# A change to a kernel

A Trainium2 kernel in raw Bass. Each change is traced through the code before it is run; then its result is given, and at the end why.

## The inputs

From the reference program:

~~~python
kernel_name = 'mk_conv_preact_d4_conv_nhwc64_99d737'
~~~

The reference program's inputs, by name, type and shape:

~~~text
x: float32 [4, 128, 64, 64]
L0_conv_W_in: float32 [256, 64]
L0_conv_conv_w: float32 [128, 4]
L0_conv_conv_b: float32 [128]
L0_conv_W_x: float32 [36, 128]
L0_conv_W_dt: float32 [128, 4]
L0_conv_b_dt: float32 [128]
L0_conv_A_log: float32 [128, 16]
L0_conv_Dp: float32 [128]
L0_conv_W_out: float32 [64, 128]
L1_conv_W_in: float32 [256, 64]
L1_conv_conv_w: float32 [128, 4]
L1_conv_conv_b: float32 [128]
L1_conv_W_x: float32 [36, 128]
L1_conv_W_dt: float32 [128, 4]
L1_conv_b_dt: float32 [128]
L1_conv_A_log: float32 [128, 16]
L1_conv_Dp: float32 [128]
L1_conv_W_out: float32 [64, 128]
L2_conv_conv_w: float32 [16, 128]
L2_conv_W1: float32 [3456, 3456]
L2_conv_b1: float32 [3456]
L2_conv_W2: float32 [3456, 3328]
L2_conv_b2: float32 [3328]
L2_conv_out_w: float32 [128, 13]
~~~

## The kernel

This version passes the check below. Parts that the changes do not touch are left out, as marked.

~~~python
import concourse.bass as bass
from concourse import mybir
from contextlib import ExitStack
fp32 = mybir.dt.float32
fp32r = mybir.dt.float32r
fp16 = mybir.dt.float16
bf16 = mybir.dt.bfloat16
ALU = mybir.AluOpType
ACT = mybir.ActivationFunctionType
AX = mybir.AxisListType
EXP_LN_TABLES = "natural_log_exp_and_others"
P = 128
B, T, N, F = 4, 128, 64, 64
PIX = N * F
G = F // 2
D = 128
S = 16
R = 4
TAPS = 4
BANK = 512
def wait(eng, sem, value):
    if isinstance(value, int) and value <= 0:
        return
    eng.wait_ge(sem, value)
# ... lines 25 to 32 left out
    def sb(self, name, shape, dt=fp32):
        return self.stack.enter_context(self.nc.sbuf_tensor(f"{self.tag}_{name}", shape, dt))
    def ps(self, name, shape, dt=fp32):
        return self.stack.enter_context(self.nc.psum_tensor(f"{self.tag}_{name}", shape, dt))
# ... lines 37 to 48 left out
            def _(sp):
                for s in self.taken:
                    sp.sem_clear(s)
        return self.stack.__exit__(*e)
def group_norm_stats(nc, sem, tag, X, C, scale_g, bias_g):
    with Memory(nc, tag) as m:
# ... lines 55 to 71 left out
        with nc.Block() as block:
# ... lines 73 to 108 left out
            def _(pe):
                pe.wait_ge(s_chain, 1)
                nc.tensor.matmul(mean_ps[:, 0:B * G], C["mean_of_pairs"][:, :], pair_sum[:, :],
                                 start=True, stop=True).then_inc(s_mean, 1)
                pe.wait_ge(s_chain, 6)
                nc.tensor.matmul(var_ps[:, 0:B * G], C["mean_of_sums"][:, :], spread[:, :],
                                 start=True, stop=True).then_inc(s_var, 1)
            @block.scalar
            def _(act):
                act.wait_ge(s_chain, 7)
                nc.scalar.activation(root[:, :], var[:, :], ACT.Sqrt).then_inc(s_root, 1)
def mamba_weights(nc, sem, tag, W, C, M):
    with Memory(nc, tag + "w") as m:
# ... lines 122 to 131 left out
        z_ps = m.ps("z_ps", [P, BANK])
        x_ps = m.ps("x_ps", [P, BANK])
# ... lines 134 to 138 left out
        s_turn = sem(f"{tag}_weights_transposed")
# ... lines 140 to 142 left out
        with nc.Block() as block:
            @block.sync
            def _(sp):
# ... lines 146 to 156 left out
            def _(act):
                act.wait_ge(s_load, 9 * 16)
                nc.scalar.activation(M["A"][:, :], M["A"][:, :], ACT.Exp).then_inc(s_exp, 1)
            @block.vector
            def _(dve):
                dve.wait_ge(s_load, 9 * 16)
                for k in range(TAPS):
                    back = TAPS - 1 - k
                    nc.vector.tensor_scalar(taps[:, back // 2, back % 2, :], w_in[:, 0, :], cw[:, k:k + 1], None,
                                            ALU.mult).then_inc(s_taps, 1)
                nc.vector.tensor_copy(taps[:, 2, 0, :], w_in[:, 1, :]).then_inc(s_taps, 1)
                nc.vector.tensor_scalar(M["neg_conv_b"][:, :], M["conv_b"][:, :], -1.0, None, ALU.mult)
                nc.vector.tensor_scalar(M["diag_Dp"][:, :], C["ident"][:, :], dp[:, 0:1], None, ALU.mult)
                dve.wait_ge(s_exp, 1)
                nc.vector.tensor_scalar(M["A"][:, :], M["A"][:, :], -1.0, None, ALU.mult)
# ... lines 172 to 180 stand in the diff
            @block.tensor
            def _(pe):
                pe.wait_ge(s_load, 9 * 16)
                pe.wait_ge(s_taps, TAPS + 1)
                ident = C["ident"]
                for k in range(2):
                    last = nc.tensor.transpose(tap_ps[:, k * D:(k + 1) * D],
                                               taps[:, k, :, :].rearrange("p c f -> p (c f)"), ident[:, :])
                last.then_inc(s_turn, 1)
                nc.tensor.transpose(z_ps[0:F, 0:D], taps[:, 2, 0, :], ident[:, :]).then_inc(s_turn, 1)
                nc.tensor.transpose(x_ps[:, 0:R + 2 * S], wx[:, :],
                                    ident[0:R + 2 * S, 0:R + 2 * S]).then_inc(s_turn, 1)
# ... lines 193 to 196 left out
def mamba_norm(nc, sem, tag, scale_g, bias_g, C, scale_c, bias_c):
    with Memory(nc, tag + "n") as m:
        rows = m.sb("rows", [1, 2, B, 2, F])
# ... lines 200 to 202 left out
        with nc.Block() as block:
            @block.vector
            def _(dve):
# ... lines 206 to 216 left out
            def _(pe):
                pe.wait_ge(s_rows, 8)
                for k in range(2):
                    for b in range(B):
                        nc.tensor.matmul(cols[:, k * B + b:k * B + b + 1],
                                         rows[0:1, k, b, :, :].rearrange("p c f -> p (c f)"),
                                         C["one"][0:1, 0:1], start=True, stop=True).then_inc(s_cols, 1)
CHUNK_N = 8
CHUNKS = B * N // CHUNK_N
# ... lines 226 to 543 stand in the diff
        def behind(c, par, s, lag):
# ... lines 545 to 557 stand in the diff
            act_unit(act, c, par, s)
            if prep:
# ... lines 560 to 607 stand in the diff
                for k in range(S):
                    act_prep(act, 0, 0, k)
                run(act, act_both)
            @block.vector
            def _(dve):
# ... lines 613 to 623 stand in the diff
                nc.gpsimd.memset(zero[:, :], 0.0).then_inc(s_edge, 1)
                for slot in range(DECAYS):
                    nc.gpsimd.memset(decay[:, slot, :].rearrange("p (q t) -> p q t", t=T)[:, :, 0:1],
                                     0.0).then_inc(s_zero, 1)
# ... lines 628 to 634 stand in the diff
ROWS = GRID * GRID * B
TOP = L // 10
OC = P // 10 + 1
HID = TOP * P + L
KT = HID // P
OUT = L * OC
WCOLS = 4 * BANK
WSLOTS = 4
ROWS_PER_BANK = 16
def top_blocks(nc, sem, tag, X, C, W, scale_g, bias_g):
    with Memory(nc, tag) as m:
# ... lines 646 to 659 left out
        xt = m.sb("xt", [P, 4, 2, P])
# ... lines 661 to 682 left out
        with Memory(nc, tag + "a") as a:
# ... lines 684 to 696 left out
            s_turn = sem(f"{tag}_choice_turned")
            s_pick = sem(f"{tag}_picker_ready")
            s_xt = sem(f"{tag}_block_turned")
# ... lines 700 to 703 left out
                def _(sp):
                    sp.dma_start(conv_w, W["conv_w"]).then_inc(s_load, 16)
                    sp.dma_start(out_w, W["out_w"]).then_inc(s_load, 16)
                    for i in range(WSLOTS):
                        load_tile(sp, i)
                @block.gpsimd
                def _(pool):
                    nc.gpsimd.memset(shift, 0.0).then_inc(s_clear, 1)
# ... lines 712 to 931 left out
    kept = {2: nc.dram_tensor(f"{tag}_kept2", (P, B * n2), fp32, kind="Internal").ap(),
            4: nc.dram_tensor(f"{tag}_kept4", (P, B * n4), fp32, kind="Internal").ap()}
# ... lines 934 to 937 left out
        for scale, n in ((4, n4), (2, n2)):
# ... lines 939 to 943 left out
        move(nc, sem, tag + "back", [(result[k][:, :, :].rearrange("p b n -> p (b n)"), kept[k]) for k in (2, 4)])
        for scale in (2, 4):
# ... lines 946 to 950 left out
        def _(sp):
            for dst, src in pairs:
                sp.dma_start(dst, src).then_inc(s, 16)
            sp.wait_ge(s, 16 * len(pairs))
def average(nc, sem, tag, X, pooled, scale_g, bias_g):
    with Memory(nc, tag + "v") as m:
        pair = m.sb("pair", [P, N * G])
# ... lines 958 to 985 left out
def attention(nc, sem, tag, C, n, small, full, small_out):
    W = min(BANK, n)
    NB = n // W
# ... lines 989 to 994 left out
    with Memory(nc, tag) as m:
# ... lines 996 to 1005 left out
        ident = m.sb("ident16", [P, P], fp16)
# ... lines 1007 to 1021 left out
        s_one = sem(f"{tag}_ones_set")
# ... lines 1023 to 1044 left out
        s_out = sem(f"{tag}_normalised")
        s_x = sem(f"{tag}_x_updated")
# ... lines 1047 to 1087 left out
            nc.tensor.transpose(t_ps[0:MT, 0:P], row_max[:, :], C["ident"][:, :]).then_inc(s_rt, 1)
# ... lines 1089 to 1147 left out
        def pe_sum(pe, block, par):
            wait(pe, s_log, block)
            if adders:
                wait(pe, s_add, (block + 1) * ADDS)
            for k in range(2):
                src = acc[k][:, par, :] if adders else e[:, k, :]
                last = nc.tensor.matmul(sum_ps[:, 0:W], ones[:, :], src, start=(k == 0), stop=(k == 1))
            last.then_inc(s_sum, 1)
# ... lines 1156 to 1207 left out
        SUM_AT, INVERSE_AT, OUT_AT, UPDATE_AT = 4, 5, 6, 7
# ... lines 1209 to 1249 left out
        with nc.Block() as block_:
            @block_.sync
            def _(sp):
                for b in range(B):
                    sp_close(sp, b)
# ... lines 1255 to 1270 left out
            def _(act):
                act.preload_act_table_set(EXP_LN_TABLES)
                act_close(act, 0)
                for b in range(B):
                    blocks(act, act_block, b)
                    act_inverse(act, (b + 1) * NB - 1, PAR)
                    if b + 1 < B:
                        act_close(act, b + 1)
            @block_.vector
            def _(dve):
                nc.vector.memset(ones[:, :], 1.0).then_inc(s_one, 1)
                nc.vector.memset(ones_row[:, :], 1.0).then_inc(s_one, 1)
                nc.vector.tensor_copy(ident[:, :], C["ident"][:, :]).then_inc(s_one, 1)
# ... lines 1284 to 1297 left out
            def _(pool):
                for b in range(B):
                    blocks(pool, pool_block, b)
                    pool_out(pool, b, NB - 1, (b + 1) * NB - 1, PAR)
def enlarge(nc, sem, tag, X, small, scale):
    w = N // scale
    half = scale // 2
    far = [(half - k - 0.5) / scale for k in range(half)]
    with Memory(nc, tag) as m:
        part = m.sb("part", [P, N * w])
# ... lines 1308 to 1310 left out
        with nc.Block() as block:
            @block.vector
            def _(dve):
# ... lines 1314 to 1327 left out
                for b in range(B):
                    src = small[:, b, :].rearrange("p (h w) -> p h w", w=w)
                    stretch(src, tall[:, :].rearrange("p (h s w) -> p h s w", s=scale, w=w),
                            part[:, 0:w * w].rearrange("p (h w) -> p h w", w=w))
                    stretch(tall[:, :].rearrange("p (h w) -> p w h", w=w),
                            wide[:, :].rearrange("p (h w s) -> p w s h", w=w, s=scale),
                            part[:, :].rearrange("p (h w) -> p w h", w=w))
                    xb = X[:, b * PIX:(b + 1) * PIX]
                    done(nc.vector.tensor_tensor(xb, xb, wide[:, :], ALU.add))
                    dve.wait_ge(s_step, n_step[0])
def constants(nc, sem, C, x, X):
# ... lines 1339 to 1369 stand in the diff
        @block.sync
        def _(sp):
            for b in range(B):
                sp.dma_start(out[b].rearrange("t n f -> t (n f)"), X[:, b * PIX:(b + 1) * PIX]).then_inc(s, 16)
            sp.wait_ge(s, B * 16)
def program(nc, ins, out):
    stack = ExitStack()
    with stack:
        def sem(name):
            return stack.enter_context(nc.semaphore(name))
        def sb(name, shape, dt=fp32):
            return stack.enter_context(nc.sbuf_tensor(name, shape, dt))
        X = sb("X", [P, B * PIX])
        C = {"ident": sb("ident", [P, P]), "mean_of_pairs": sb("mean_of_pairs", [P, P]),
             "mean_of_sums": sb("mean_of_sums", [P, P]), "one": sb("one", [P, P])}
# ... lines 1385 to 1397 stand in the diff
                    scale_c = lm.sb("scale_c", [P, CHUNKS])
                    bias_c = lm.sb("bias_c", [P, CHUNKS])
                    W = {k: ins[f"L{layer}_conv_{k}"] for k in
                         ("W_in", "conv_w", "conv_b", "W_x", "W_dt", "b_dt", "A_log", "Dp", "W_out")}
                    mamba_weights(nc, sem_l, tag, W, C, M)
                    group_norm_stats(nc, sem_l, tag + "g", X, C, scale_g, bias_g)
                    mamba_norm(nc, sem_l, tag, scale_g, bias_g, C, scale_c, bias_c)
                    mamba_layer(nc, sem_l, tag, X, C, M, scale_c, bias_c)
        group_norm_stats(nc, sem, "l2g", X, C, scale_g, bias_g)
        top_blocks(nc, sem, "l2", X, C, {k: ins[f"L2_conv_{k}"] for k in
                   ("conv_w", "W1", "b1", "W2", "b2", "out_w")}, scale_g, bias_g)
        group_norm_stats(nc, sem, "l3g", X, C, scale_g, bias_g)
# ... lines 1410 to 1424 left out
~~~

## The check

Each version is built for the chip and then run in the instruction-level simulator with its race detector on. The run must end, and the outputs must be finite and agree with the reference within bounds. A version can fail by a data race, a semaphore race, a deadlock, NaN or inf, wrong values, a read of memory that it has not written, or a refusal by the build. The simulator fills memory that was never written with NaN and refuses most reads of bytes that still belong to an earlier tile.

## Change 1, to the kernel above

~~~diff
--- before.py
+++ after.py
@@ -172,9 +172,11 @@
                 dve.wait_ge(s_turn, 5)
                 nc.vector.tensor_copy(wdt_t[:, :], dt_ps[0:R, 0:D]).then_inc(s_wdt, 1)
                 nc.vector.tensor_copy(M["w_u"][:, :], tap_ps[:, 0:2 * D])
-                nc.vector.tensor_copy(M["w_z"][:, :], z_ps[0:F, 0:D])
+                nc.vector.tensor_copy(M["w_z"][0:F, :], z_ps[0:F, 0:D])
+                nc.vector.memset(M["w_z"][F:P, :], 0.0)
                 for part in range(4):
-                    nc.vector.tensor_copy(M["w_bc"][:, part * 2 * S:(part + 1) * 2 * S], x_ps[:, R:R + 2 * S])
+                    nc.vector.tensor_copy(M["w_bc"][:, part * 2 * S:part * 2 * S + S], x_ps[:, R + part // 2 * S:R + part // 2 * S + S])
+                    nc.vector.tensor_copy(M["w_bc"][:, part * 2 * S + S:(part + 1) * 2 * S], x_ps[:, R:R + S])
                 nc.vector.tensor_copy(M["w_out"][:, :], out_ps[:, 0:F])
                 dve.wait_ge(s_fused, 1)
                 nc.vector.tensor_copy(M["w_dt"][:, :], f_ps[:, 0:D])
@@ -226,318 +228,275 @@
 COLS = CHUNK_N * F
 HALF = CHUNK_N // 2 * T
 TOK = 2 * HALF
-PARTS = 4 * 2 * S
-PREP_PE = ["turn"] + [f"{k}{h}" for h in range(2) for k in ("u", "z", "dt", "bc")]
-SHIFT = 5
+BLOCK = 2 * S
 LAG = 3
-DECAYS, DRIVES, STATES, C_ROWS, PRODUCTS = 2, 2, 2, 4, 4
-OUT_AT, ADD_AT = 12, 14
-PAIRED = (3, 15)
+PAIRS, DECAYS, STATES, C_ROWS = 2, 4, 4, 4
+C_AT = 2 * BLOCK
+GATE_AT, OUT_AT, ADD_AT = 2, 14, 15
+LOAD_AT, C_WRITE_AT = 8, 11
 def mamba_layer(nc, sem, tag, X, C, M, scale_c, bias_c):
+    c_dram = nc.dram_tensor(f"{tag}_c_rows", (2, S, TOK), fp32, kind="Internal").ap()
     with Memory(nc, tag) as m:
         xs = m.sb("xs", [P, CHUNK_N, 2, F])
-        xt = m.sb("xt", [P, 2, HALF])
-        zero = m.sb("zero", [P, CHUNK_N // 2])
-        u = m.sb("u", [P, 2, TOK])
+        xt = m.sb("xt", [P, TOK])
+        zero = m.sb("zero", [P, CHUNK_N])
+        u = m.sb("u", [P, TOK])
         dt = m.sb("dt", [P, 2, TOK])
         dtu = m.sb("dtu", [P, 2, TOK])
         sz = m.sb("sz", [P, 2, TOK])
-        bc = m.sb("bc", [PARTS, 2, TOK], bf16)
-        rest = m.sb("rest", [PARTS, HALF])
-        gu = m.sb("gu", [P, HALF])
-        gz = m.sb("gz", [P, HALF])
-        ed = m.sb("ed", [P, HALF])
-        pos = m.sb("pos", [P, HALF])
-        one_e = m.sb("one_e", [P, HALF])
-        ln_e = m.sb("ln_e", [P, HALF])
-        lost = m.sb("lost", [P, HALF])
+        bc = m.sb("bc", [P, 2, TOK], fp32r)
+        c_out = m.sb("c_out", [P, TOK])
+        gu = m.sb("gu", [P, TOK])
+        gz = m.sb("gz", [P, TOK])
+        ln_e = m.sb("ln_e", [P, TOK])
+        pos = m.sb("pos", [P, TOK])
         decay = m.sb("decay", [P, DECAYS, TOK])
-        drive = m.sb("drive", [P, DRIVES, TOK])
         state = m.sb("state", [P, STATES, TOK])
         c_row = m.sb("c_row", [P, C_ROWS, TOK])
-        hc = m.sb("hc", [P, PRODUCTS, TOK])
         yz = m.sb("yz", [P, TOK])
-        b_ps = [m.ps(f"b_ps{h}", [P, BANK]) for h in range(2)]
-        c_ps = [m.ps(f"c_ps{h}", [P, BANK]) for h in range(2)]
-        y_ps = [m.ps(f"y_ps{h}", [P, BANK]) for h in range(2)]
-        even_ps = m.ps("even_ps", [P, BANK])
-        odd_ps = m.ps("odd_ps", [P, BANK])
+        b_ps = [m.ps(f"b_ps{i}", [P, TOK]) for i in range(PAIRS)]
+        y_ps = m.ps("y_ps", [P, TOK])
+        prep_ps = m.ps("prep_ps", [P, TOK])
         s_xs = sem(f"{tag}_xs_loaded")
-        s_prep = sem(f"{tag}_prep_product")
+        s_turn = sem(f"{tag}_x_turned")
         s_edge = sem(f"{tag}_edges_cleared")
         s_xtr = sem(f"{tag}_xt_read_in")
         s_xt = sem(f"{tag}_xt_ready")
-        s_su = sem(f"{tag}_sigmoid_u")
-        s_sz = sem(f"{tag}_sigmoid_z")
+        s_pu = sem(f"{tag}_u_product")
+        s_gu = sem(f"{tag}_sigmoid_u")
         s_u = sem(f"{tag}_u_ready")
-        s_szr = sem(f"{tag}_silu_z_ready")
-        s_abs = sem(f"{tag}_dt_abs_relu_exp")
+        s_pbc = sem(f"{tag}_bc_product")
+        s_hi = sem(f"{tag}_bc_high")
+        s_cc = sem(f"{tag}_c_copied")
+        s_lo = sem(f"{tag}_bc_low")
+        s_cw = sem(f"{tag}_c_written")
+        s_pdt = sem(f"{tag}_dt_matmul")
+        s_pos = sem(f"{tag}_dt_relu")
+        s_abs = sem(f"{tag}_dt_abs_exp")
+        s_ln = sem(f"{tag}_ln_ready")
         s_one = sem(f"{tag}_one_plus_e")
-        s_ln = sem(f"{tag}_ln_ready")
         s_lost = sem(f"{tag}_lost_ready")
         s_log1p = sem(f"{tag}_log1p_ready")
         s_dt = sem(f"{tag}_dt_ready")
         s_dtu = sem(f"{tag}_dtu_ready")
-        s_hi = sem(f"{tag}_bc_high")
-        s_rest = sem(f"{tag}_bc_rest")
-        s_mid = sem(f"{tag}_bc_middle")
-        s_lo = sem(f"{tag}_bc_low")
+        s_pz = sem(f"{tag}_z_product")
+        s_gz = sem(f"{tag}_sigmoid_z")
+        s_sz = sem(f"{tag}_silu_z_ready")
         s_zero = sem(f"{tag}_starts_cleared")
         s_b = sem(f"{tag}_b_row")
-        s_c = sem(f"{tag}_c_row")
         s_decay = sem(f"{tag}_decay_ready")
         s_drive = sem(f"{tag}_drive_ready")
         s_scan = sem(f"{tag}_state_ready")
-        s_crow = sem(f"{tag}_c_copied")
+        s_crow = [sem(f"{tag}_c_row_loaded_{i}") for i in range(C_ROWS)]
         s_hc = sem(f"{tag}_hc_ready")
-        s_pair = sem(f"{tag}_pair_added")
         s_y = sem(f"{tag}_y_summed")
         s_yz = sem(f"{tag}_yz_ready")
         s_out = sem(f"{tag}_out_product")
         s_x = sem(f"{tag}_x_updated")
-        NPREP = len(PREP_PE)
         def half(h):
             return slice(h * HALF, (h + 1) * HALF)
-        def prep_at(c, name):
-            return c * NPREP + PREP_PE.index(name) + 1
-        def pairs_done(c, s):
-            return c * len(PAIRED) + PAIRED.index(s) + 1
-        def load_xs(sp, c):
-            wait(sp, s_prep, prep_at(c - 1, "turn"))
-            src = X[:, bass.ds(c * COLS, COLS)].rearrange("p (n f) -> p n f", f=F)
+        def load_xs(sp, n):
+            wait(sp, s_turn, n)
+            src = X[:, bass.ds(n * COLS, COLS)].rearrange("p (n f) -> p n f", f=F)
             sp.dma_start(xs[:, :, 0, :], src).then_inc(s_xs, 16)
             sp.dma_start(xs[1:P, :, 1, :], src[0:P - 1]).then_inc(s_xs, 16)
-        def pe_prep(pe, c, par, k):
-            ident = C["ident"]
+        def write_c(sp, n, par):
+            wait(sp, s_cc, n + 1)
+            sp.dma_start(c_dram[par], c_out[C_AT:C_AT + S, :]).then_inc(s_cw, 16)
+        def load_c(sp, c, par, s):
+            unit = c * S + s
+            if s == 0:
+                wait(sp, s_cw, 16 * (c + 1))
+            wait(sp, s_hc, unit + 1 - C_ROWS)
+            sp.dma_start(c_row[:, s % C_ROWS, :], c_dram[par, s].partition_broadcast(P)).then_inc(s_crow[s % C_ROWS], 16)
+        def pe_prep(pe, n, par, k):
             if k == 0:
-                wait(pe, s_xs, 32 * (c + 1))
-                wait(pe, s_rest, 2 * c)
-                wait(pe, s_x, c - 2)
-                for h, bank in enumerate((even_ps, odd_ps)):
-                    for j in range(CHUNK_N // 2):
-                        last = nc.tensor.transpose(bank[:, j * T:(j + 1) * T],
-                                                   xs[:, h * CHUNK_N // 2 + j, :, :].rearrange("p k f -> p (k f)"),
-                                                   ident[:, :])
-                last.then_inc(s_prep, 1)
-            for h in range(2):
-                at = k - SHIFT * h
-                if at == 1:
-                    if h == 0:
-                        wait(pe, s_xt, 2 * (c + 1))
-                    else:
-                        wait(pe, s_abs, 3 * (2 * c) + 2)
-                    src = xt[:, h, :].rearrange("p (j t) -> p j t", t=T)
-                    dst = odd_ps[:, :].rearrange("p (j t) -> p j t", t=T)
-                    for pair in range(2):
-                        back = 2 * pair
-                        last = nc.tensor.matmul(dst[:, :, back:T], M["w_u"][:, pair * D:(pair + 1) * D],
-                                                src[:, :, 0:T - back], start=(pair == 0), stop=(pair == 1))
-                    last.then_inc(s_prep, 1)
-                if at == 2:
-                    if h == 1:
-                        wait(pe, s_rest, 2 * c + 1)
-                    nc.tensor.matmul(even_ps[:, :], M["w_z"][:, :], xt[0:F, h, :],
-                                     start=True, stop=True).then_inc(s_prep, 1)
-                if at == 4:
-                    wait(pe, s_u, 2 * c + h + 1)
-                    nc.tensor.matmul(odd_ps[:, :], M["w_dt"][:, :], u[:, par, half(h)],
-                                     start=True, stop=True).then_inc(s_prep, 1)
-                if at == 5:
-                    wait(pe, s_szr, 2 * c + h + 1)
-                    nc.tensor.matmul(even_ps[:, :], M["w_bc"][:, :], u[:, par, half(h)],
-                                     start=True, stop=True).then_inc(s_prep, 1)
+                wait(pe, s_xs, 32 * (n + 1))
+                wait(pe, s_x, n - 2)
+                for j in range(CHUNK_N):
+                    last = nc.tensor.transpose(prep_ps[:, j * T:(j + 1) * T],
+                                               xs[:, j, :, :].rearrange("p k f -> p (k f)"), C["ident"][:, :])
+                last.then_inc(s_turn, 1)
+            if k in (1, 2):
+                h = k - 1
+                if h == 0:
+                    wait(pe, s_xt, n + 1)
+                src = xt[:, half(h)].rearrange("p (j t) -> p j t", t=T)
+                dst = prep_ps[:, half(h)].rearrange("p (j t) -> p j t", t=T)
+                for pair in range(2):
+                    back = 2 * pair
+                    last = nc.tensor.matmul(dst[:, :, back:T], M["w_u"][:, pair * D:(pair + 1) * D],
+                                            src[:, :, 0:T - back], start=(pair == 0), stop=(pair == 1))
+                if h == 1:
+                    last.then_inc(s_pu, 1)
+            if k == 5:
+                wait(pe, s_u, n + 1)
+                for h in range(2):
+                    last = nc.tensor.matmul(prep_ps[:, half(h)], M["w_bc"][:, :], u[:, half(h)], start=True, stop=True)
+                last.then_inc(s_pbc, 1)
+            if k == 7:
+                wait(pe, s_cc, n + 1)
+                wait(pe, s_lo, n + 1)
+                for h in range(2):
+                    last = nc.tensor.matmul(prep_ps[:, half(h)], M["w_dt"][:, :], u[:, half(h)], start=True, stop=True)
+                last.then_inc(s_pdt, 1)
+            if k == 10:
+                wait(pe, s_lost, n + 1)
+                for h in range(2):
+                    last = nc.tensor.matmul(prep_ps[:, half(h)], M["w_z"][:, :], xt[:, half(h)], start=True, stop=True)
+                last.then_inc(s_pz, 1)
         def pe_rows(pe, c, par, s):
             unit = c * S + s
             if s == 0:
-                wait(pe, s_lo, 2 * (c + 1))
+                wait(pe, s_lo, c + 1)
+            wait(pe, s_scan, unit + 1 - PAIRS)
             for h in range(2):
-                wait(pe, s_drive, 2 * unit + h - 1)
-                nc.tensor.matmul(b_ps[h][:, :], C["pick"][:, s * P:(s + 1) * P], bc[:, par, half(h)],
-                                 start=True, stop=True).then_inc(s_b, 1)
-            for h in range(2):
-                wait(pe, s_crow, 2 * unit + h - 1)
-                nc.tensor.matmul(c_ps[h][:, :], C["pick"][:, (S + s) * P:(S + s + 1) * P], bc[:, par, half(h)],
-                                 start=True, stop=True).then_inc(s_c, 1)
+                last = nc.tensor.matmul(b_ps[s % PAIRS][:, half(h)], C["pick"][:, s * P:(s + 1) * P],
+                                        bc[:, par, half(h)], start=True, stop=True)
+            last.then_inc(s_b, 1)
         def pe_sum(pe, c, par, s):
             unit = c * S + s
             if s == 0:
-                wait(pe, s_yz, 2 * c)
+                wait(pe, s_yz, c)
                 for h in range(2):
-                    nc.tensor.matmul(y_ps[h][:, :], M["diag_Dp"][:, :], u[:, par, half(h)], start=True, stop=False)
-            if s + 1 in PAIRED:
-                return
-            if s in PAIRED:
-                wait(pe, s_pair, pairs_done(c, s))
-            else:
-                wait(pe, s_hc, unit + 1)
+                    nc.tensor.matmul(y_ps[:, half(h)], M["diag_Dp"][:, :], u[:, half(h)], start=True, stop=False)
+            wait(pe, s_hc, unit + 1)
             for h in range(2):
-                nc.tensor.matmul(y_ps[h][:, :], C["ident"][:, :], hc[:, s % PRODUCTS, half(h)], start=False,
-                                 stop=(s == S - 1)).then_inc(s_y, 3 if s in PAIRED and h else 1)
+                last = nc.tensor.matmul(y_ps[:, half(h)], C["ident"][:, :], state[:, s % STATES, half(h)], start=False,
+                                        stop=(s == S - 1))
+            last.then_inc(s_y, 1)
         def pe_out(pe, c, prep):
-            wait(pe, s_yz, 2 * (c + 1))
+            wait(pe, s_yz, c + 1)
             if prep:
-                wait(pe, s_abs, 3 * 2 * (c + 3) - 1)
+                wait(pe, s_sz, c + 3)
             else:
                 wait(pe, s_x, c)
             for n in range(CHUNK_N):
-                last = nc.tensor.matmul(odd_ps[:, n * F:(n + 1) * F], yz[:, n * T:(n + 1) * T],
+                last = nc.tensor.matmul(prep_ps[:, n * F:(n + 1) * F], yz[:, n * T:(n + 1) * T],
                                         M["w_out"][:, :], start=True, stop=True)
             last.then_inc(s_out, 1)
-        def act_prep(act, c, par, k):
-            if k == 0:
-                wait(act, s_prep, prep_at(c, "turn"))
-                wait(act, s_prep, prep_at(c - 1, "z1"))
-                wait(act, s_edge, 2)
-                for h, bank in enumerate((even_ps, odd_ps)):
-                    nc.scalar.activation(xt[:, h, :], bank[:, :], ACT.Identity, scale=scale_c[:, bass.ds(c, 1)],
-                                         bias=bias_c[:, bass.ds(c, 1)]).then_inc(s_xtr, 1)
-                for h in range(2):
-                    wait(act, s_xtr, 2 * c + h + 1)
-                    first = xt[F:P, h, :].rearrange("p (j t) -> p j t", t=T)[:, :, 0]
-                    nc.scalar.activation(first, zero[F:P, :], ACT.Copy).then_inc(s_xt, 1)
-            for h in range(2):
-                n = 2 * c + h
-                at = k - SHIFT * h
-                if at == 2:
-                    wait(act, s_prep, prep_at(c, f"u{h}"))
-                    wait(act, s_u, n)
-                    nc.scalar.activation(gu[:, :], odd_ps[:, :], ACT.Exp, scale=-1.0,
-                                         bias=M["neg_conv_b"][:, 0:1]).then_inc(s_su, 1)
-                    wait(act, s_su, 3 * n + 1)
-                    nc.scalar.activation(gu[:, :], gu[:, :], ACT.Ln, bias=1.0).then_inc(s_su, 1)
-                if at == 3:
-                    wait(act, s_prep, prep_at(c, f"z{h}"))
-                    wait(act, s_szr, n)
-                    nc.scalar.activation(gz[:, :], even_ps[:, :], ACT.Exp, scale=-1.0).then_inc(s_sz, 1)
-                    wait(act, s_su, 3 * n + 2)
-                    nc.scalar.activation(gu[:, :], gu[:, :], ACT.Exp, scale=-1.0).then_inc(s_su, 1)
-                if at == 4:
-                    wait(act, s_sz, 3 * n + 1)
-                    nc.scalar.activation(gz[:, :], gz[:, :], ACT.Ln, bias=1.0).then_inc(s_sz, 1)
-                    wait(act, s_sz, 3 * n + 2)
-                    nc.scalar.activation(gz[:, :], gz[:, :], ACT.Exp, scale=-1.0).then_inc(s_sz, 1)
-                if at == 5:
-                    wait(act, s_prep, prep_at(c, f"dt{h}"))
-                    wait(act, s_lost, n)
-                    nc.scalar.activation(ed[:, :], odd_ps[:, :], ACT.Abs, bias=M["b_dt"][:, 0:1]).then_inc(s_abs, 1)
-                    wait(act, s_dt, n)
-                    nc.scalar.activation(pos[:, :], odd_ps[:, :], ACT.Relu, bias=M["b_dt"][:, 0:1]).then_inc(s_abs, 1)
-                if at == 6:
-                    wait(act, s_abs, 3 * n + 1)
-                    nc.scalar.activation(ed[:, :], ed[:, :], ACT.Exp, scale=-1.0).then_inc(s_abs, 1)
-                    wait(act, s_prep, prep_at(c, f"bc{h}"))
-                    if h == 0:
-                        wait(act, s_c, 2 * S * (c - 1))
-                    nc.scalar.activation(bc[:, par, half(h)], even_ps[:, :], ACT.Copy).then_inc(s_hi, 1)
-                if at == 7:
-                    wait(act, s_one, n + 1)
-                    wait(act, s_log1p, n)
-                    nc.scalar.activation(ln_e[:, :], one_e[:, :], ACT.Ln).then_inc(s_ln, 1)
-                if at == 8:
-                    wait(act, s_rest, n + 1)
-                    wait(act, s_hi, n + 1)
-                    nc.scalar.activation(bc[4 * S:, par, half(h)], rest[4 * S:, :], ACT.Copy).then_inc(s_mid, 1)
+        def act_prep(act, n, par, k):
+            if k == 1:
+                wait(act, s_turn, n + 1)
+                wait(act, s_pz, n)
+                if is_first(n):
+                    wait(act, s_edge, 2)
+                nc.scalar.activation(xt[:, :], prep_ps[:, :], ACT.Identity, scale=scale_c[:, bass.ds(n, 1)],
+                                     bias=bias_c[:, bass.ds(n, 1)]).then_inc(s_xtr, 1)
+                wait(act, s_xtr, n + 1)
+                first = xt[F:P, :].rearrange("p (j t) -> p j t", t=T)[:, :, 0]
+                nc.scalar.activation(first, zero[F:P, :], ACT.Copy).then_inc(s_xt, 1)
+            if k == 3:
+                wait(act, s_pu, n + 1)
+                wait(act, s_log1p, n)
+                nc.scalar.activation(gu[:, :], prep_ps[:, :], ACT.Exp, scale=-1.0,
+                                     bias=M["neg_conv_b"][:, 0:1]).then_inc(s_gu, 1)
+                wait(act, s_gu, 3 * n + 1)
+                nc.scalar.activation(gu[:, :], gu[:, :], ACT.Ln, bias=1.0).then_inc(s_gu, 1)
+            if k == 4:
+                wait(act, s_gu, 3 * n + 2)
+                nc.scalar.activation(gu[:, :], gu[:, :], ACT.Exp, scale=-1.0).then_inc(s_gu, 1)
+            if k == 6:
+                wait(act, s_pbc, n + 1)
+                wait(act, s_b, S * (n - 1))
+                nc.scalar.activation(bc[:, par, :], prep_ps[:, :], ACT.Copy).then_inc(s_hi, 1)
+                wait(act, s_cw, 16 * n)
+                nc.scalar.activation(c_out[C_AT:C_AT + BLOCK, :], prep_ps[C_AT:C_AT + BLOCK, :],
+                                     ACT.Copy).then_inc(s_cc, 1)
+            if k == 8:
+                wait(act, s_pdt, n + 1)
+                wait(act, s_dt, n)
+                nc.scalar.activation(pos[:, :], prep_ps[:, :], ACT.Relu, bias=M["b_dt"][:, 0:1]).then_inc(s_pos, 1)
+                wait(act, s_pos, n + 1)
+                nc.scalar.activation(prep_ps[:, :], prep_ps[:, :], ACT.Abs, bias=M["b_dt"][:, 0:1]).then_inc(s_abs, 1)
+                wait(act, s_abs, 2 * n + 1)
+                nc.scalar.activation(prep_ps[:, :], prep_ps[:, :], ACT.Exp, scale=-1.0).then_inc(s_abs, 1)
+            if k == 9:
+                wait(act, s_abs, 2 * n + 2)
+                nc.scalar.activation(ln_e[:, :], prep_ps[:, :], ACT.Ln, bias=1.0).then_inc(s_ln, 1)
+            if k == 11:
+                wait(act, s_pz, n + 1)
+                wait(act, s_sz, n)
+                nc.scalar.activation(gz[:, :], prep_ps[:, :], ACT.Exp, scale=-1.0).then_inc(s_gz, 1)
+                wait(act, s_gz, 3 * n + 1)
+                nc.scalar.activation(gz[:, :], gz[:, :], ACT.Ln, bias=1.0).then_inc(s_gz, 1)
+            if k == 12:
+                wait(act, s_gz, 3 * n + 2)
+                nc.scalar.activation(gz[:, :], gz[:, :], ACT.Exp, scale=-1.0).then_inc(s_gz, 1)
         def act_unit(act, c, par, s):
             unit = c * S + s
             if s == 0:
-                wait(act, s_dt, 2 * (c + 1))
-                wait(act, s_zero, 2)
+                wait(act, s_dt, c + 1)
+                if is_first(c):
+                    wait(act, s_zero, DECAYS)
             wait(act, s_scan, unit + 1 - DECAYS)
             seq = lambda a: a.rearrange("p (q t) -> p q t", t=T)[:, :, 1:T]
             nc.scalar.activation(seq(decay[:, s % DECAYS, :]), seq(dt[:, par, :]), ACT.Exp,
                                  scale=M["A"][:, s:s + 1]).then_inc(s_decay, 1)
-            for h in range(2):
-                wait(act, s_c, 2 * unit + h + 1)
-                if h == 0:
-                    wait(act, s_hc, unit + 1 - C_ROWS)
-                nc.scalar.activation(c_row[:, s % C_ROWS, half(h)], c_ps[h][:, :], ACT.Copy).then_inc(s_crow, 1)
-        def dve_prep(dve, c, par, k):
-            for h in range(2):
-                n = 2 * c + h
-                at = k - SHIFT * h
-                if at == 3:
-                    wait(dve, s_su, 3 * n + 3)
-                    if h == 0:
-                        wait(dve, s_y, 2 * (S * (c - 2) + 1))
-                        wait(dve, s_dtu, 2 * (c - 1))
-                    nc.vector.scalar_tensor_tensor(u[:, par, half(h)], odd_ps[:, :], M["conv_b"][:, 0:1],
-                                                   gu[:, :], ALU.add, ALU.mult).then_inc(s_u, 1)
-                if at == 4:
-                    wait(dve, s_sz, 3 * n + 3)
-                    if h == 0:
-                        wait(dve, s_yz, 2 * (c - 1))
-                    nc.vector.tensor_tensor(sz[:, par, half(h)], even_ps[:, :], gz[:, :], ALU.mult).then_inc(s_szr, 1)
-                if at == 6:
-                    wait(dve, s_abs, 3 * n + 3)
-                    wait(dve, s_ln, n)
-                    wait(dve, s_lost, n)
-                    nc.vector.tensor_scalar(one_e[:, :], ed[:, :], 1.0, None, ALU.add).then_inc(s_one, 1)
-                    wait(dve, s_hi, n + 1)
-                    wait(dve, s_lo, n)
-                    nc.vector.tensor_tensor(rest[4 * S:, :], even_ps[4 * S:, :],
-                                            bc[4 * S:, par, half(h)], ALU.subtract).then_inc(s_rest, 1)
-                    wait(dve, s_one, n + 1)
-                    wait(dve, s_log1p, n)
-                    nc.vector.scalar_tensor_tensor(lost[:, :], one_e[:, :], -1.0, ed[:, :],
-                                                   ALU.add, ALU.subtract).then_inc(s_lost, 1)
-                if at == 8:
-                    wait(dve, s_mid, n + 1)
-                    nc.vector.tensor_tensor(bc[6 * S:, par, half(h)], rest[6 * S:, :],
-                                            bc[6 * S:, par, half(h)], ALU.subtract).then_inc(s_lo, 1)
+        def dve_prep(dve, n, par, k):
+            if k == 4:
+                wait(dve, s_gu, 3 * n + 3)
+                wait(dve, s_y, S * (n - 1) + 1)
+                wait(dve, s_dtu, n)
+                nc.vector.scalar_tensor_tensor(u[:, :], prep_ps[:, :], M["conv_b"][:, 0:1],
+                                               gu[:, :], ALU.add, ALU.mult).then_inc(s_u, 1)
+            if k == 7:
+                wait(dve, s_cc, n + 1)
+                wait(dve, s_hi, n + 1)
+                nc.vector.tensor_tensor(bc[BLOCK:2 * BLOCK, par, :], prep_ps[BLOCK:2 * BLOCK, :],
+                                        bc[BLOCK:2 * BLOCK, par, :], ALU.subtract).then_inc(s_lo, 1)
+            if k == 9:
+                wait(dve, s_ln, n + 1)
+                nc.vector.tensor_scalar(gu[:, :], prep_ps[:, :], 1.0, None, ALU.add).then_inc(s_one, 1)
+            if k == 10:
+                wait(dve, s_one, n + 1)
+                nc.vector.scalar_tensor_tensor(gu[:, :], gu[:, :], -1.0, prep_ps[:, :],
+                                               ALU.add, ALU.subtract).then_inc(s_lost, 1)
+            if k == 13:
+                wait(dve, s_gz, 3 * n + 3)
+                nc.vector.tensor_tensor(sz[:, par, :], prep_ps[:, :], gz[:, :], ALU.mult).then_inc(s_sz, 1)
         def dve_drive(dve, c, par, s):
             unit = c * S + s
             if s == 0:
-                wait(dve, s_dtu, 2 * (c + 1))
-            wait(dve, s_scan, unit + 1 - DRIVES)
-            for h in range(2):
-                wait(dve, s_b, 2 * unit + h + 1)
-                nc.vector.tensor_tensor(drive[:, s % DRIVES, half(h)], dtu[:, par, half(h)], b_ps[h][:, :],
-                                        ALU.mult).then_inc(s_drive, 1)
+                wait(dve, s_dtu, c + 1)
+            wait(dve, s_b, unit + 1)
+            nc.vector.tensor_tensor(b_ps[s % PAIRS][:, :], dtu[:, par, :], b_ps[s % PAIRS][:, :],
+                                    ALU.mult).then_inc(s_drive, 1)
         def dve_scan(dve, c, par, s):
             unit = c * S + s
             wait(dve, s_decay, unit + 1)
-            wait(dve, s_drive, 2 * unit + 2)
-            wait(dve, s_hc, unit + 1 - STATES)
-            nc.vector.tensor_tensor_scan(state[:, s % STATES, :], decay[:, s % DECAYS, :], drive[:, s % DRIVES, :], 0.0,
+            wait(dve, s_drive, unit + 1)
+            wait(dve, s_y, unit + 1 - STATES)
+            nc.vector.tensor_tensor_scan(state[:, s % STATES, :], decay[:, s % DECAYS, :], b_ps[s % PAIRS][:, :], 0.0,
                                          ALU.mult, ALU.add).then_inc(s_scan, 1)
-        def dve_pair(dve, c, s):
-            wait(dve, s_hc, c * S + s + 1)
-            nc.vector.tensor_tensor(hc[:, s % PRODUCTS, :], hc[:, (s - 1) % PRODUCTS, :], hc[:, s % PRODUCTS, :],
-                                    ALU.add).then_inc(s_pair, 1)
         def dve_gate(dve, c, par):
-            for h in range(2):
-                wait(dve, s_y, 2 * S * c + 2 * (S - 1) + h + 1)
-                wait(dve, s_out, c)
-                nc.vector.tensor_tensor(yz[:, half(h)], sz[:, par, half(h)], y_ps[h][:, :],
-                                        ALU.mult).then_inc(s_yz, 1)
+            wait(dve, s_y, S * (c + 1))
+            wait(dve, s_out, c)
+            nc.vector.tensor_tensor(yz[:, :], sz[:, par, :], y_ps[:, :], ALU.mult).then_inc(s_yz, 1)
         def dve_add(dve, c):
             wait(dve, s_out, c + 1)
-            nc.vector.tensor_tensor(X[:, bass.ds(c * COLS, COLS)], X[:, bass.ds(c * COLS, COLS)], odd_ps[:, :],
+            nc.vector.tensor_tensor(X[:, bass.ds(c * COLS, COLS)], X[:, bass.ds(c * COLS, COLS)], prep_ps[:, 0:COLS],
                                     ALU.add).then_inc(s_x, 1)
-        def pool_prep(pool, c, par, k):
-            for h in range(2):
-                n = 2 * c + h
-                at = k - SHIFT * h
-                if at == 8:
-                    wait(pool, s_ln, n + 1)
-                    wait(pool, s_lost, n + 1)
-                    nc.gpsimd.tensor_tensor(ln_e[:, :], ln_e[:, :], lost[:, :], ALU.subtract).then_inc(s_log1p, 1)
-                    wait(pool, s_log1p, n + 1)
-                    if h == 0:
-                        wait(pool, s_decay, S * (c - 1))
-                        wait(pool, s_drive, 2 * S * (c - 1))
-                    nc.gpsimd.tensor_tensor(dt[:, par, half(h)], ln_e[:, :], pos[:, :], ALU.add).then_inc(s_dt, 1)
-                if at == 9:
-                    wait(pool, s_dt, n + 1)
-                    wait(pool, s_u, n + 1)
-                    nc.gpsimd.tensor_tensor(dtu[:, par, half(h)], dt[:, par, half(h)], u[:, par, half(h)],
-                                            ALU.mult).then_inc(s_dtu, 1)
+        def pool_prep(pool, n, par, k):
+            if k == 11:
+                wait(pool, s_ln, n + 1)
+                wait(pool, s_lost, n + 1)
+                nc.gpsimd.tensor_tensor(ln_e[:, :], ln_e[:, :], gu[:, :], ALU.subtract).then_inc(s_log1p, 1)
+            if k == 12:
+                wait(pool, s_log1p, n + 1)
+                wait(pool, s_pos, n + 1)
+                wait(pool, s_decay, S * (n - 1))
+                nc.gpsimd.tensor_tensor(dt[:, par, :], ln_e[:, :], pos[:, :], ALU.add).then_inc(s_dt, 1)
+            if k == 13:
+                wait(pool, s_dt, n + 1)
+                wait(pool, s_u, n + 1)
+                wait(pool, s_drive, S * (n - 1))
+                nc.gpsimd.tensor_tensor(dtu[:, par, :], dt[:, par, :], u[:, :], ALU.mult).then_inc(s_dtu, 1)
         def pool_product(pool, c, par, s):
             unit = c * S + s
             wait(pool, s_scan, unit + 1)
-            wait(pool, s_crow, 2 * unit + 2)
-            wait(pool, s_y, 2 * (unit + 1 - PRODUCTS))
-            nc.gpsimd.tensor_tensor(hc[:, s % PRODUCTS, :], state[:, s % STATES, :], c_row[:, s % C_ROWS, :],
+            wait(pool, s_crow[s % C_ROWS], 16 * (c * S // C_ROWS + s // C_ROWS + 1))
+            nc.gpsimd.tensor_tensor(state[:, s % STATES, :], state[:, s % STATES, :], c_row[:, s % C_ROWS, :],
                                     ALU.mult).then_inc(s_hc, 1)
         def is_first(c):
             return isinstance(c, int) and c == 0
@@ -545,13 +504,19 @@
             if s >= lag:
                 return c, par, s - lag
             return None if is_first(c) else (c - 1, 1 - par, S + s - lag)
+        def sp_unit(sp, c, par, s, prep):
+            load_c(sp, c, par, s)
+            if s == LOAD_AT and prep and not (isinstance(c, int) and c + 2 >= CHUNKS):
+                load_xs(sp, c + 2)
+            if s == C_WRITE_AT and prep:
+                write_c(sp, c + 1, 1 - par)
         def pe_unit(pe, c, par, s, prep):
             pe_rows(pe, c, par, s)
-            if prep:
-                pe_prep(pe, c + 1, 1 - par, s)
             late = behind(c, par, s, LAG)
             if late:
                 pe_sum(pe, *late)
+            if prep:
+                pe_prep(pe, c + 1, 1 - par, s)
             if s == OUT_AT and not is_first(c):
                 pe_out(pe, c - 1, prep)
         def act_both(act, c, par, s, prep):
@@ -560,48 +525,53 @@
                 act_prep(act, c + 1, 1 - par, s)
         def dve_unit(dve, c, par, s, prep):
             dve_drive(dve, c, par, s)
-            dve_scan(dve, c, par, s)
-            pair = behind(c, par, s, 2)
-            if pair and pair[2] in PAIRED:
-                dve_pair(dve, pair[0], pair[2])
-            if s == LAG - 1 and not is_first(c):
+            if s == GATE_AT and not is_first(c):
                 dve_gate(dve, c - 1, 1 - par)
             if prep:
                 dve_prep(dve, c + 1, 1 - par, s)
             if s == ADD_AT and not is_first(c):
                 dve_add(dve, c - 1)
+            dve_scan(dve, c, par, s)
         def pool_unit(pool, c, par, s, prep):
-            if prep:
-                pool_prep(pool, c + 1, 1 - par, s)
             late = behind(c, par, s, 1)
             if late:
                 pool_product(pool, *late)
+            if prep:
+                pool_prep(pool, c + 1, 1 - par, s)
+        FIRST, LAST = 3, CHUNKS - 1
         def run(eng, unit_step):
             def chunk(c, par, prep=True):
                 for s in range(S):
                     unit_step(eng, c, par, s, prep)
-            chunk(0, 0)
-            with eng.Fori(0, (CHUNKS - 2) // 2) as i:
-                chunk(2 * i + 1, 1)
-                chunk(2 * i + 2, 0)
-            chunk(CHUNKS - 1, 1, False)
-        last = CHUNKS - 1
+            for c in range(FIRST):
+                chunk(c, c % 2)
+            with eng.Fori(0, (CHUNKS - 2 - FIRST) // 2) as i:
+                chunk(2 * i + FIRST, FIRST % 2)
+                chunk(2 * i + FIRST + 1, 1 - FIRST % 2)
+            chunk(LAST - 1, 1 - LAST % 2)
+            chunk(LAST, LAST % 2, False)
         with nc.Block() as block:
             @block.sync
             def _(sp):
                 sp.wait_ge(s_edge, 1)
                 load_xs(sp, 0)
-                with sp.Fori(0, CHUNKS - 1) as i:
-                    load_xs(sp, i + 1)
+                load_xs(sp, 1)
+                write_c(sp, 0, 0)
+                for c in range(CHUNKS):
+                    for k in range(S):
+                        sp_unit(sp, c, c % 2, k, c < LAST)
                 sp.wait_ge(s_xs, 32 * CHUNKS)
+                sp.wait_ge(s_cw, 16 * CHUNKS)
+                for i in range(C_ROWS):
+                    sp.wait_ge(s_crow[i], 16 * CHUNKS * S // C_ROWS)
             @block.tensor
             def _(pe):
                 for k in range(S):
                     pe_prep(pe, 0, 0, k)
                 run(pe, pe_unit)
                 for s in range(S - LAG, S):
-                    pe_sum(pe, last, 1, s)
-                pe_out(pe, last, False)
+                    pe_sum(pe, LAST, LAST % 2, s)
+                pe_out(pe, LAST, False)
             @block.scalar
             def _(act):
                 act.preload_act_table_set(EXP_LN_TABLES)
@@ -613,11 +583,8 @@
                 for k in range(S):
                     dve_prep(dve, 0, 0, k)
                 run(dve, dve_unit)
-                for s in (S - 2, S - 1):
-                    if s in PAIRED:
-                        dve_pair(dve, last, s)
-                dve_gate(dve, last, 1)
-                dve_add(dve, last)
+                dve_gate(dve, LAST, LAST % 2)
+                dve_add(dve, LAST)
             @block.gpsimd
             def _(pool):
                 nc.gpsimd.memset(xs[0:1, :, 1, :], 0.0).then_inc(s_edge, 1)
@@ -628,7 +595,7 @@
                 for k in range(S):
                     pool_prep(pool, 0, 0, k)
                 run(pool, pool_unit)
-                pool_product(pool, last, 1, S - 1)
+                pool_product(pool, LAST, LAST % 2, S - 1)
 GRID = 4
 SIDE = N // GRID
 L = SIDE * SIDE
@@ -1339,31 +1306,35 @@
     s_set = sem("constants_set")
     s_done = sem("constants_done")
     s_x = sem("x_loaded")
-    with nc.Block() as block:
-        @block.sync
-        def _(sp):
-            for b in range(B):
-                sp.dma_start(X[:, b * PIX:(b + 1) * PIX], x[b].rearrange("t n f -> t (n f)")).then_inc(s_x, 16)
-            sp.wait_ge(s_x, B * 16)
-        @block.vector
-        def _(dve):
-            nc.vector.memset(C["mean_of_pairs"][:, :], 1.0 / (2 * P))
-            nc.vector.memset(C["mean_of_sums"][:, :], 1.0 / (P * 2 * N))
-            nc.vector.memset(C["one"][:, :], 1.0)
-        @block.gpsimd
-        def _(pool):
-            nc.gpsimd.memset(C["ident"][:, :], 0.0).then_inc(s_set, 1)
-            nc.gpsimd.memset(C["pick"][:, :], 0.0).then_inc(s_set, 1)
-            pool.wait_ge(s_set, 2)
-            nc.gpsimd.affine_select(out=C["ident"][:, :], in_=C["ident"][:, :], compare_op=ALU.not_equal, fill=1.0,
-                                    base=0, pattern=[[-1, P]], channel_multiplier=1).then_inc(s_done, 1)
-            rows = C["pick"][:, :].rearrange("k (s m) -> k s m", m=P)
-            for at, part in enumerate((0, 2, 3)):
-                if at:
-                    pool.wait_ge(s_done, at + 1)
-                nc.gpsimd.affine_select(out=rows, in_=rows, compare_op=ALU.not_equal, fill=1.0,
-                                        base=-2 * S * part, pattern=[[-1, 2 * S], [0, P]],
-                                        channel_multiplier=1).then_inc(s_done, 1)
+    with Memory(nc, "constants") as m:
+        pick = m.sb("pick", [P, S * P])
+        with nc.Block() as block:
+            @block.sync
+            def _(sp):
+                for b in range(B):
+                    sp.dma_start(X[:, b * PIX:(b + 1) * PIX], x[b].rearrange("t n f -> t (n f)")).then_inc(s_x, 16)
+                sp.wait_ge(s_x, B * 16)
+            @block.vector
+            def _(dve):
+                nc.vector.memset(C["mean_of_pairs"][:, :], 1.0 / (2 * P))
+                nc.vector.memset(C["mean_of_sums"][:, :], 1.0 / (P * 2 * N))
+                nc.vector.memset(C["one"][:, :], 1.0)
+                dve.wait_ge(s_done, 3)
+                nc.vector.tensor_copy(C["pick"][:, :], pick[:, :])
+            @block.gpsimd
+            def _(pool):
+                nc.gpsimd.memset(C["ident"][:, :], 0.0).then_inc(s_set, 1)
+                nc.gpsimd.memset(pick[:, :], 0.0).then_inc(s_set, 1)
+                pool.wait_ge(s_set, 2)
+                nc.gpsimd.affine_select(out=C["ident"][:, :], in_=C["ident"][:, :], compare_op=ALU.not_equal, fill=1.0,
+                                        base=0, pattern=[[-1, P]], channel_multiplier=1).then_inc(s_done, 1)
+                rows = pick[:, :].rearrange("k (s m) -> k s m", m=P)
+                for part in range(2):
+                    if part:
+                        pool.wait_ge(s_done, part + 1)
+                    nc.gpsimd.affine_select(out=rows, in_=rows, compare_op=ALU.not_equal, fill=1.0,
+                                            base=-BLOCK * part, pattern=[[-1, S], [0, P]],
+                                            channel_multiplier=1).then_inc(s_done, 1)
 def store_x(nc, sem, X, out):
     s = sem("x_stored")
     with nc.Block() as block:
@@ -1385,13 +1356,13 @@
         scale_g = sb("scale_g", [P, B * G])
         bias_g = sb("bias_g", [P, B * G])
         with Memory(nc, "mamba") as m:
-            C["pick"] = m.sb("pick", [PARTS, 2 * S * P], bf16)
+            C["pick"] = m.sb("pick", [P, S * P], fp32r)
             constants(nc, sem, C, ins["x"], X)
             for layer in range(2):
                 tag = f"l{layer}"
                 with Memory(nc, tag + "m") as lm, Semaphores(nc) as sem_l:
-                    M = {"w_u": lm.sb("w_u", [P, 2 * D]), "w_z": lm.sb("w_z", [F, D]), "w_dt": lm.sb("w_dt", [P, D]),
-                         "w_bc": lm.sb("w_bc", [P, PARTS]), "w_out": lm.sb("w_out", [P, F]),
+                    M = {"w_u": lm.sb("w_u", [P, 2 * D]), "w_z": lm.sb("w_z", [P, D]), "w_dt": lm.sb("w_dt", [P, D]),
+                         "w_bc": lm.sb("w_bc", [P, 4 * BLOCK]), "w_out": lm.sb("w_out", [P, F]),
                          "diag_Dp": lm.sb("diag_Dp", [P, D]), "A": lm.sb("A", [P, S]),
                          "conv_b": lm.sb("conv_b", [P, 1]), "neg_conv_b": lm.sb("neg_conv_b", [P, 1]),
                          "b_dt": lm.sb("b_dt", [P, 1])}
~~~

### Trace

1. Hunks in order.
- `mamba_weights`: `w_z` becomes 128 rows with zeros in F:P. `w_bc` columns are rearranged in 32-column parts.
- Constants: `BLOCK`, `PAIRS`, `DECAYS=4`, `STATES=4`, `C_ROWS=4`, `GATE_AT=2`, `OUT_AT=14`, `ADD_AT=15`.
- `mamba_layer` buffers: `c_dram` in DRAM, `c_out`, whole-chunk `u`/`xt`, and `bc` in fp32r. PSUM holds `b_ps0`, `b_ps1`, `y_ps` and one shared `prep_ps`, each TOK wide. There is a new semaphore set.
- `load_xs`, `write_c`, `load_c`, `pe_prep`, `pe_rows`, `pe_sum`, `pe_out`: new waits.
- `act_prep`, `dve_prep`, `pool_prep`, drive, scan, gate, add and product: rewritten. The drive now sits in `b_ps` and the product in `state`.
- Unit order and `run`: three static chunks, a loop, two static chunks. SP is fully unrolled.
- `constants`: a temporary fp32 `pick`, copied into fp32r `C["pick"]`.
- `program`: shapes of `pick` and `w_z`; `w_bc` is now written `[P, 4 * BLOCK]`, the same 128 columns.

2. PSUM space. TOK = 2*512 = 1024 fp32 = 4096 bytes, two banks. Four such tensors take eight banks, exactly what exists. Each matmul targets `half(h)`, 512 columns, one bank. `pe_out` writes 8*64 = 512 columns, also one bank.

3. SBUF. X takes 65536 bytes, constants about 3 KiB, `pick` 8192, layer weights under 4 KiB. The `mamba_layer` buffers come to 118816 bytes. The sum is near 195 KiB against about 208 KiB usable, so the margin exceeds 5 KiB.

4. Is the row layout of `w_bc` consistent with the picker? Parts 0 and 1 take B in the first 16 columns, and parts 2 and 3 take C. Every second 16 columns take B. So `bc` rows 0-15 and 32-47 are B, and rows 64-79 are C. The picker sets ones where k = s and k = 32+s. Row 32+s holds the low part after `bc[BLOCK:2 * BLOCK]` is subtracted from the product. High plus low gives B. `c_out[C_AT:C_AT + S]` is rows 64-79, C in fp32. The values agree.

5. `constants`: `s_done` reaches 1 for ident, then 2 and 3. The second part waits for 2 and DVE waits for 3 before its copy. All rows of `pick` come from the memset, so nothing unwritten is read.

6. Operand legality. `dve_drive` has one PSUM input (`b_ps`) and one SBUF input, and the scan likewise. `gu` with `prep_ps` at k = 10 is also one of each. Pool's `tensor_tensor` calls touch only `ln_e`, `gu`, `pos`, `dt`, `dtu`, `u`, `state` and `c_row`, all SBUF. The `w_z` matmul now contracts 128 rows. Rows F:P of `w_z` are zeroed and those of `xt` are written, so no NaN enters.

7. C rows through DRAM. `load_c(c, 0)` waits `s_cw >= 16(c+1)`. `write_c(c+1)` at s = 11 overwrites the parity of chunk c-1. `load_c(c, 11)` just before it waits `s_hc >= 16c+8`, so every product of c-1, each gated on its own row's load, is finished. Each of the four `s_crow` semaphores has one DMA in flight: a reload of a slot follows the product that waited for the previous load. That closes.

8. `state` reuse: scan unit waits `s_y >= unit-3`, so PE has read the slot. `b_ps` reuse: `pe_rows` waits `s_scan >= unit-1`, after the scan that read that pair. `decay` reuse is guarded by `s_scan`. `y_ps`: the first sum of c waits `s_yz >= c`.

9. `prep_ps` is one buffer for the turn, u, bc, dt, z and the output product. Its hand-offs inside chunk n: turn -> ACT `s_xtr`/`s_xt` -> u matmuls -> ACT `gu`, DVE `s_u` -> bc matmul (waits `s_u`) -> ACT and DVE (`s_cc`, `s_lo`) -> dt matmul (waits both) -> ACT and DVE `s_lost` -> z matmul (waits `s_lost`) -> ACT `gz`, DVE `s_sz`. Each PE overwrite waits for the last reader, up to z. Who orders the next chunk's turn after the z readers?

10. The turn's waits are `wait(pe, s_xs, 32 * (n + 1))` and `wait(pe, s_x, n - 2)`. A middle trip, n = 5 in chunk 4: `s_x >= 3`, meaning the add of chunk 2, made by DVE at s = 15 of chunk 3 after z at k = 13. This is ordered.

11. n = 2, in chunk 1, s = 0: `s_x >= 0` is skipped. `pe_rows` for unit 16 waits `s_scan >= 15`, the scan of unit 14. DVE issues `dve_prep` k = 13 in unit 13, before that scan, and its queue is strict FIFO. The sz read of n = 1 has therefore been passed.

12. n = 1, in chunk 0, s = 0. PE ends its prologue at k = 10 with the z matmuls of chunk 0 (`s_pz`), k = 11 to 15 doing nothing. It then runs `pe_rows(0, 0)`: `wait(pe, s_lo, 1)` was already met before dt, and `wait(pe, s_scan, -1)` is skipped by `value <= 0`. Two matmuls go to `b_ps0`. `behind(0, 0, 0, 3)` returns None. `pe_prep(1, 1, 0)` waits `s_xs >= 64` and `s_x >= -1`, the latter skipped. Eight transposes then write all of `prep_ps`.

13. Does `s_xs >= 64` carry an order with the z readers? `load_xs(sp, 1)` follows only `sp.wait_ge(s_edge, 1)` and `wait(sp, s_turn, 1)`, the turn of chunk 0, and SP issues it before `write_c(0)`. Neither waits for `s_gz` or `s_sz`. That load can land long before z is even computed. No link exists.

14. The other side: ACT at k = 11 waits `s_pz >= 1` and reads `prep_ps[:, :]` into `gz`, 1024 columns. Then come Ln and Exp on `gz`, then DVE at k = 13 waits `s_gz >= 3` and reads `prep_ps[:, :]` for `sz[:, 0]`. Against that long chain PE needs only two row matmuls before its transposes. The DVE read therefore falls after or during the overwrite. The only PE wait on `s_sz` stands in `pe_out`, reached first in chunk 1.

15. Remaining places: `pe_out(c-1)` at s = 14 waits `s_sz >= c+2`, the z of n = c+1, which DVE did in unit 13, so no cycle. `dve_prep` k = 4 for n = 1 waits `s_y >= 1`, made by PE in unit 3. No deadlock shows. The lines left out in `Memory` and `mamba_weights` do not bear on `prep_ps` order.

16. Weighing. The transposes of chunk 1 write `prep_ps` with nothing ordering them after ACT's and DVE's reads of chunk 0's z product. This holds on every schedule and is met at the first layer's start. The Trainium skill's PSUM page also makes a PE write against another engine's read in one bank and quadrant a collision. Wrong `sz` values would follow, but the race detector should speak first. The forecast is a data race on `prep_ps`.

Verdict before the run: it fails with a data race (chance of passing: 5 in 100).

### Result

The version failed with a data race.

~~~text
PsumBankConflict: PSUM bank conflict (core 0): Activation READ(l0_prep_ps) and the earlier PE WRITE(l0_prep_ps) both use PSUM bank 6, partitions 0-31, and nothing orders them: the earlier instruction is PE instruction #41 and engine Activation is only synchronized with PE instructions through #35.
Prior Instruction I-1574 :  PE Matmult out=[dt.float32@l0_prep_ps_set+384:[[1024, 128], [1, 128]]] in=[dt.float32@ident_set:[[128, 128], [1, 128]], dt.float32@l0_xs_set+384:[[1024, 128], [1, 128]]] start_tensor_calc=True stop_tensor_calc=True is_transpose=True tile_size=(128, 128) tile_position=(0, 0) 
Current Instruction I-2607 : ACT Activation wait:S[l0_z_product]>=1 out=[dt.float32@l0_gz_set:[[1024, 128], [1, 1024]]] in=[dt.float32@l0_prep_ps_set:[[1024, 128], [1, 1024]], 0, -1, 0] func=ActivationFunctionType.Exp  update:S[l0_sigmoid_z]++1
~~~

## Trying a fix

Steps 12 to 14 found it: PE #41 is a chunk 1 transpose, while the gz Exp knows PE only through #35. The turn needs `s_sz >= n`, which also covers ACT's read. Separately, `FIRST = 3` omits chunk 29: 27 // 2 = 13 trips end at 28.

~~~diff
--- before.py
+++ after.py
@@ -314,4 +314,5 @@
                 wait(pe, s_xs, 32 * (n + 1))
                 wait(pe, s_x, n - 2)
+                wait(pe, s_sz, n)
                 for j in range(CHUNK_N):
                     last = nc.tensor.transpose(prep_ps[:, j * T:(j + 1) * T],
@@ -539,5 +540,5 @@
             if prep:
                 pool_prep(pool, c + 1, 1 - par, s)
-        FIRST, LAST = 3, CHUNKS - 1
+        FIRST, LAST = 2, CHUNKS - 1
         def run(eng, unit_step):
             def chunk(c, par, prep=True):
~~~

DVE increments `s_sz` after `s_gz`, so both z reads precede the next turn. DVE makes that count in its prologue or the previous chunk's unit 13, before it needs the turn: no cycle appears. With `FIRST = 2`, fourteen trips cover chunks 2 to 29, with alternating parity, then 30 and 31; otherwise SP would stall on chunk 29. Remaining risks are the fp32r rounding of B and orderings that the early stop hid. Chance of passing: 77 in 100.

The patched version passed the check.

The run confirms that the two edits together pass, though not on a chip. It tested neither alone, so the need for `FIRST = 2` rests on the count of chunks. `wait(pe, s_sz, n)` cures the fault and adds order only at n = 1, since later turns were already ordered. It gives up the overlap of chunk 1's turn with the z reads of chunk 0; chunk 2 moves from static code into the loop.

## Why change 1 failed

PE may refill `prep_ps` only after its last reader is done. That follows from the shared buffer in the code; the Trainium skill's PSUM page also asks for order by bank and quadrant. Before the change, `even_ps` and `odd_ps` were separate, and the turn had `wait(pe, s_rest, 2 * c)`.

The second rule is that static and looped chunks together must cover 0 to 31 once each, because the waits count chunks by number.

A chip could be harmed too: accesses that overlap in one bank and quadrant raise `PSUM_COLLISION`, and otherwise z may be overwritten before it is read.

The trace in hindsight. The forecast was right. Step 12 decided it, with 13 and 14 closing the links. The message confirms ACT's read; the DVE read remains traced, not run.

Step 15 is false: "No deadlock shows." With FIRST at 3, chunk 29 is left out, so n = 30 is not prepared. `s_lo` stops at 30 while `pe_rows` of chunk 30 waits for 31: a hang, not run, hidden by the earlier race. The patched version does not have it: 14 trips cover chunks 2 to 29, and 30 and 31 follow.

To carry over. When several buffers are merged into one that is reused, check that each refill, and above all the first ones, where lagged waits are zero or negative, is ordered after the last reader, by a direct wait or through other waits as in step 11. When a loop is split into static and looped chunks, list the indices it covers.
